# A change to a kernel

A Trainium2 kernel in raw Bass. Each change is traced through the code before it is run; then its result is given, and at the end why.

## The inputs

The reference program's inputs, by name, type and shape:

~~~text
x: float32 [8, 256, 128]
ctx_1024: float32 [8, 256, 128]
L0_attn_W_dkv: float32 [128, 32]
L0_attn_W_uk: float32 [32, 512]
L0_attn_W_uv: float32 [32, 512]
L0_attn_W_dq: float32 [128, 64]
L0_attn_W_uq: float32 [64, 512]
L0_attn_W_qr: float32 [64, 256]
L0_attn_W_kr: float32 [128, 32]
L0_attn_W_out: float32 [512, 128]
L0_attn_idx_wq: float32 [128, 256]
L0_attn_idx_wk: float32 [128, 64]
L0_attn_idx_w: float32 [4]
L0_attn_raw_delta: float32 [16]
L0_ffn_gate_w: float32 [8, 128]
L0_ffn_w1: float32 [8, 128, 512]
L0_ffn_b1: float32 [8, 512]
L0_ffn_w2: float32 [8, 512, 128]
L0_ffn_b2: float32 [8, 128]
~~~

## The kernel

This version passes the check below. Parts that the changes do not touch are left out, as marked.

~~~python
from contextlib import ExitStack
import numpy as np
import concourse.bass as bass
from concourse import mybir
from concourse.mybir import EngineType
ALU = mybir.AluOpType
ACT = mybir.ActivationFunctionType
F32 = mybir.dt.float32
BF16 = mybir.dt.bfloat16
U32 = mybir.dt.uint32
F32R = mybir.dt.float32r
I32 = mybir.dt.int32
AX = mybir.AxisListType.X
NB, L, DM = 8, 256, 128
# ... lines 15 to 18 left out
NE, FF = 8, 512
TQ = 16
NT = L // TQ
T0 = WIN // TQ
SLOTS = TQ * FAR
SW = 96 + 4 * FAR
SCALE = (DH + DR) ** -0.5
EPS = 1e-5
TAKEN = -3.4e38
NS = 20
SCORES_AT = (5.5, 6, 7, 8, 9.5, 10.5, 11.5, 12.5)
LEAD_A, LEAD_C, LEAD_D = 2, 2, 4
def most_tiles(batches):
    return (2 * len(batches) * L + NE * 127) // 128
GROUPS = tuple((b, most_tiles(b)) for b in ((0,), (1, 2), (3, 4), (5, 6)))
DENSE = NB - 1
GROUP_OF = [next(g for g, (b, _) in enumerate(GROUPS) if n in b) for n in range(DENSE)]
FIRST_TILE = [sum(n for _, n in GROUPS[:g]) for g in range(len(GROUPS) + 1)]
TILES = FIRST_TILE[-1]
ALONE = 3
NX, NW, NO, NG = 4, 4, 3, 2
W2_AT, B2_AT = FF + FF // 128, 2 * FF + FF // 128
WB = B2_AT + DM
# ... lines 42 to 47 stand in the diff
    for g, (batches, most) in enumerate(GROUPS):
        for k in range(-2, most + 1):
            here = next(p for p in free if p >= (batches[-1] + 2, FIRST_SLOT))
# ... lines 51 to 66 stand in the diff
    c["ident"] = np.eye(128)
    c["key_no"] = np.stack([p, p % 64, 128 + p % 64], 1)
    def cut(t, n):
        s = np.arange(n)[None, :]
        return np.where(s <= t - WIN, 3e38, np.where(s > t, -1e30 * (1 + s / 256.0), -3e38))
    c["cut_a"] = cut(64 + p[:, None], 128)
    c["cut_b"] = cut(192 + p[:64, None], 192)
    half = DR // 2
    theta = 1.0 / 10000.0 ** (2.0 * np.arange(half) / DR)
    t = p[:, None] + 128 * np.arange(2)[None, :]
    pos = np.stack([t, t + np.maximum(0, t - (WIN - 1)), t], 1)
    ang = pos[..., None] * theta
    fac = np.array([SCALE, SCALE, 1.0])[None, :, None, None]
    two = lambda a, b: np.stack([a, b], 3).reshape(128, -1)
    co, si = np.cos(ang) * fac, np.sin(ang) * fac
    c["cos2"], c["sin2"] = two(co, co), two(si, si)
    c["ssin2"], c["scos2"] = two(-si, si), two(-co, co)
    rank = WIN + np.arange(FAR)
    ar = theta[np.arange(32) % half][:, None] * rank[None, :]
    sg = np.where(np.arange(32) < half, -1.0, 1.0)[:, None]
    z = np.zeros((32, FAR))
    c["rank_a"] = np.concatenate([z, np.cos(ar), sg * np.sin(ar), z])
# ... lines 89 to 95 left out
    def table(f, sc, d):
# ... lines 97 to 99 left out
    for n, sc, d in (("q", scale, dec), ("k", 1 / scale, 1 / dec)):
        c["cos_" + n] = table(np.cos, sc, d).reshape(128, 256)
        c["sin_" + n] = (table(np.sin, sc, d) * sign).reshape(128, 256)
# ... lines 103 to 120 left out
    def __init__(self, sem, per, lead=0):
        self.sem, self.per, self.lead = sem, per, lead
    def at(self, n, k):
        return (n + self.lead) * self.per + k
# ... lines 125 to 141 left out
class Inst:
    def __init__(self, n, par, half):
        self.n, self.par, self.half = n, par, half
        self.first, self.last = (isinstance(n, int) and n == k for k in (0, NB - 1))
C_USES = (("out", "V"), ("keys0", "A"), ("state", "V"), ("keys1", "A"), ("query_dims", "A"), ("queries0", "A"),
          ("scores0", "V"), ("scores1", "V"), ("scores2", "V"), ("scores3", "V"), ("queries1", "A"),
          ("scores4", "V"), ("scores5", "V"), ("scores6", "V"), ("scores7", "V"), ("retained", "V"), ("tokens", "A"))
C_AT = {name: k for k, (name, _) in enumerate(C_USES)}
C_BY = "".join(by for _, by in C_USES)
def build(nc, io, out):
    ctx = ExitStack()
    with ctx:
# ... lines 154 to 158 left out
        cat, parts = {}, []
        at = 0
        for name, a in con.items():
            full = np.zeros((128, a.shape[1]), np.float32)
            full[:a.shape[0]] = a
            parts.append(full)
            cat[name] = (at, at + a.shape[1])
            at += a.shape[1]
        con_dram = nc.inline_tensor(np.concatenate(parts, 1), name="shape_constants").ap()
# ... lines 168 to 231 left out
        r1, r2, rkn = (sb(n, [128, 2, DM]) for n in ("r1", "r2", "rkn"))
        rks, rqs = sb("rks", [128, 2, 4, 4, 32]), sb("rqs", [128, 2, 4, 4, 32])
# ... lines 234 to 242 left out
        before, ones = sb("before", [128, 128], BF16), sb("ones", [128, 128], BF16)
# ... lines 244 to 254 left out
        hs = qall[:, 1 - DENSE % 2, :].rearrange("p (u f c) -> p u f c", u=2, f=4)
        accd, gg = xr[:, 1 - DENSE % 2, :, :], sb("gg", [128, 2, NE])
        ot, gb = sb("ot", [128, NO, DM]), sb("gb", [128, NG, 4, DM])
        fst, fmv, fln = sb("fst", [128, 2, 6]), sb("fmv", [128, 2, 2]), sb("fln", [128, 6, 2])
# ... lines 259 to 297 left out
        c_full = sig("c_full", len(C_USES), 2)
        c_freeA = sig("c_freeA", C_BY.count("A"), 1)
        c_freeV = sig("c_freeV", C_BY.count("V"), 1)
        r_ks, r_qs = sig("r_ks", 2, 1), sig("r_qs", 2, 1)
        r_k, r_q = sig("r_k", 1, 1), sig("r_q", 1, 1)
# ... lines 303 to 306 left out
        r_v = sig("r_v", 4, 1)
        c_x1, c_x2 = sig("c_x1", 1, 1), sig("c_x2", 1, 1)
        c_av = sig("c_av", 2, 2)
        c_ret = sig("c_ret", 2, 1)
        r_full = sig("r_full", 2, 1)
        r_lg, r_ex, r_m, r_place = (sig(n, 1, 1) for n in ("r_lg", "r_ex", "r_m", "r_place"))
        own_vd, own_vf, own_ad = sig("own_vd", 12, 1), sig("own_vf", 6, 1), sig("own_ad", 1, 1)
        f_st, f_rs = sig("f_st", 1, 1), sig("f_rs", 1, 1)
        f_sum, f_root, f_ln, own_gf = sig("f_sum", 1), sig("f_root", 1), sig("f_ln", 2), sig("own_gf", 2)
        d_clear, d_sent = sig("d_clear", 0), sig("d_sent", 64)
        own_vl = sig("own_vl", 5)
        l_slot, own_vs = sig("l_slot", 1), sig("own_vs", 3)
        l_row = sig("l_row", 1)
        d_xs = [sig(f"d_xs{k}", 16) for k in range(NX)]
        d_ys = [sig(f"d_ys{k}", 16) for k in range(NO)]
        d_g = [sig(f"d_g{k}", 64) for k in range(NG)]
        d_wt = [sig(f"d_wt{k}", 16) for k in range(NW)]
        e_first, e_h, e_second, e_out = (sig(n, k) for n, k in (("e_first", 2), ("e_h", 2), ("e_second", 1), ("e_out", 1)))
        own_ve, r_gate, e_ln = sig("own_ve", 0), sig("r_gate", 1), sig("e_ln", 1)
        t_flip, t_xt, t_first, t_h, t_second, t_out = (
            sig(n, 1) for n in ("t_flip", "t_xt", "t_first", "t_h", "t_second", "t_out"))
        def tile_no(g, k):
# ... lines 329 to 335 stand in the diff
                    n = step + k
                    return Inst(n, n % 2, n // 2) if 0 <= n < NB else None
                for s in range(NS):
                    def run(f, at_, k, lead):
                        for own, i in ((at_ + lead, batch(k)), (at_ + lead - NS, batch(k + 1))):
                            if i is not None and own >= 0:
                                if own == 0:
                                    f(-1, i)
                                f(own, i)
# ... lines 345 to 352 stand in the diff
                    run(stage_d, s, -2, LEAD_D)
                    part(0)
                    run(stage_b, s + 0.25, 0, 0)
                    run(stage_a, s + 0.5, 1, LEAD_A)
                    run(stage_c, s + 0.5, -1, LEAD_C)
# ... lines 358 to 363 stand in the diff
                    if (step, s) in GATHER_AT:
# ... lines 365 to 382 stand in the diff
        def _(sp):
            for s_ in d_put + d_out:
                sp.sem_inc(s_.sem, s_.per * s_.lead)
            def load(group, count, pairs):
                for dst, src in pairs:
                    sp.dma_start(dst, src).then_inc(group.sem, 16)
                assert 16 * len(pairs) == count
            at_ = cat["ident"]
            raw = io["raw_delta"].rearrange("(o n) -> o n", o=1)
            load(d_delta, DELTA, (
                (dl[:, 0, 0:16], raw.broadcast_to([128, 16])),
                (dl[:, 0, 16:17], raw.rearrange("o (n k) -> o n k", k=1).broadcast_to([8, 16, 1])),
            ))
            load(d_weights, WEIGHTS, (
                (cst[:, at_[0]:at_[1]], con_dram[:, at_[0]:at_[1]]), (wuq[:, :], io["W_uq"]), (wuk[:, :], io["W_uk"]),
                (wuv[:, :], io["W_uv"]), (wdq[:, :], io["W_dq"]), (gate[:, :], io["gate_w"]),
            ))
            load(d_out_weights, OUT_WEIGHTS, (
                (wqr[:, :], io["W_qr"]), (wout[:, :, :], io["W_out"].rearrange("(c p) n -> p c n", p=128)),
            ))
            sp.dma_start(xn[:, 0, :, :], io["x"][0].rearrange("(t p) d -> p t d", p=128)).then_inc(d_x[0].sem, 16)
            load(d_late, LATE, (
# ... lines 405 to 411 left out
            def stage_a(s, i):
# ... lines 413 to 426 left out
            def stage_b(s, i):
# ... lines 428 to 431 left out
                if s == 3 and i.first:
# ... lines 433 to 438 left out
            def stage_c(s, i):
                pass
            def stage_d(s, i):
                pass
# ... lines 443 to 464 left out
                t = tile_no(g, k)
                sp.wait_ge(t_out.sem, t_out.at(t, 1))
                sp.dma_start(ys_dram[g][128 * k:128 * k + 128, :], ot[:, t % NO, :]).then_inc(d_ys[t % NO].sem, 16)
            def tile_list(g):
                sp.wait_ge(l_row.sem, l_row.at(g, 1))
                for k in range(NW - 1):
                    load_weights(g, k)
                sp.wait_ge(d_sent.sem, d_sent.at(GROUPS[g][0][-1], 64))
                for k in range(NX):
                    load_rows(g, k)
            def tile(g, k, q):
                n = GROUPS[g][1]
                if q == 0:
                    if k >= 0 and k + NW - 1 < n:
                        load_weights(g, k + NW - 1)
                    elif g == ALONE and k + NW - 1 >= n:
                        load_expert(k + NW - 1 - n)
                    if k >= 0 and k + NX < n:
                        load_rows(g, k + NX)
                    if 0 <= k - 1 < n:
                        store(g, k - 1)
            def collect(n):
# ... lines 487 to 492 stand in the diff
            def dense(e):
                if 0 < e and e + NW - 1 < NE:
                    load_expert(e + NW - 1)
# ... lines 496 to 502 stand in the diff
        def _(pool):
            for s_ in (own_ga, g_kv, g_q, g_spl, own_gc, r_k, r_q, r_v):
                pool.sem_inc(s_.sem, s_.per * s_.lead)
            nc.gpsimd.memset(kdn[:, :, 32:96], 0.0).then_inc(s_zero.sem, 1)
            nc.gpsimd.memset(cnm[:, :, :, :], 0.0).then_inc(s_zero.sem, 1)
            nc.gpsimd.memset(high[:, :], 0xFFFFF000).then_inc(s_zero.sem, 1)
            nc.gpsimd.memset(zt, 0.0).then_inc(s_zero.sem, 1)
            pool.wait_ge(s_zero.sem, 4)
            pool.wait_ge(s_rot.sem, 2)
            TT = nc.gpsimd.tensor_tensor
            oa = Own(pool, own_ga)
            oc = Own(pool, own_gc)
            hv = lambda ap: ap.rearrange("p (h a d) -> p h a d", a=2, d=16)
            def stage_a(s, i):
                oa.batch(s, i.n)
                if s == 6:
                    pool.wait_ge(a_soft.sem, a_soft.at(i.n, 3))
                    pool.wait_ge(a_full.sem, a_full.at(i.n - 1, 11))
                    pool.wait_ge(g_spl.sem, g_spl.at(i.n - 1, 5))
                    a = oa.did(TT(ktab[:, :, 32:64], kr[:, :, :], ka[:, :, :], ALU.add))
                    b = oa.did(TT(ktab[:, :, 64:80], kr[:, :, 16:32], ka[:, :, 16:32], ALU.add))
                    b = oa.did(TT(ktab[:, :, 80:96], kr[:, :, 0:16], ka[:, :, 0:16], ALU.add))
# ... lines 525 to 553 left out
                if s == 11:
                    pool.wait_ge(g_kv.sem, g_kv.at(i.n, 1))
                    pool.wait_ge(g_full.sem, g_full.at(i.n - 2, 12))
                    table = ktab[:, :, :].rearrange("p t c -> p (t c)")
                    pool.wait_ge(g_top.sem, g_top.at(i.n, 1))
                    TT(krest[:, :], table, ktop[:, :], ALU.subtract).then_inc(g_spl.sem, 1)
# ... lines 560 to 568 left out
            def stage_b(s, i):
                pass
# ... lines 571 to 579 left out
            def stage_c(s, i):
                oc.batch(s, i.n)
                if s == 0:
                    pool.wait_ge(d_cx[i.par].sem, d_cx[i.par].at(i.half, 32))
                    pool.wait_ge(c_full.sem, c_full.at(i.n - 1, 3))
                    pool.wait_ge(r_q.sem, r_q.at(i.n - 1, 1))
                    rotate(rkn[:, :, :], cn[:, i.par, :, :], "cos_k", "sin_k", r1, r2, r_k)
# ... lines 587 to 592 left out
                if s == 3:
                    pool.wait_ge(c_x1.sem, c_x1.at(i.n, 1))
                    pool.wait_ge(r_k.sem, r_k.at(i.n, 1))
                    rotate(rqn[:, :, :], x1[:, :, :], "cos_q", "sin_q", r1, r2, r_q)
            def stage_d(s, i):
                pass
            def collect(n):
# ... lines 600 to 611 left out
            def tile_list(g):
                if g == 0:
                    pool.wait_ge(d_clear.sem, CLEARED)
                for n in GROUPS[g][0]:
                    pool.wait_ge(l_slot.sem, l_slot.at(n, 1))
                    pool.wait_ge(c_x2.sem, c_x2.at(n, 1))
                    for k in range(2):
                        for t in range(2):
                            nc.gpsimd.indirect_dma_start(
                                xs_dram[g][:, :], bass.IndirectOffsetOnAxis(ap=slot[:, n, 2 * k + t:2 * k + t + 1], axis=0),
                                x2[:, n, t, :], None).then_inc(d_sent.sem, 16)
            def tile(g, k, q):
                pass
            os_ = Own(pool, own_gf)
            def summed(n):
                p = n % 2
                pool.wait_ge(d_g[n % NG].sem, d_g[n % NG].at(n // NG, 64))
                pool.wait_ge(d_out[p].sem, d_out[p].at(n // 2 - 1, 16))
                os_.batch(-1, n)
                a = acc[:, p, :, :]
                rows = gb[:, n % NG, :, :].rearrange("p (r t) d -> p r t d", r=2)
                gates = v8[:, n, :, 0:2].rearrange("p t (r o) -> p r t o", o=1).broadcast_to([128, 2, 2, DM])
# ... lines 634 to 639 stand in the diff
                for t in range(2):
                    nc.gpsimd.tensor_scalar(acc[:, p, t, :], acc[:, p, t, :], fmv[:, t, 0:1], fln[:, 5, t:t + 1],
                                            ALU.subtract, ALU.mult).then_inc(f_ln.sem, 1)
            def dense(e):
# ... lines 644 to 650 stand in the diff
            for s_ in (a_full, g_full, s_full, m_full, c_full, c_av, r_full):
                pe.sem_inc(s_.sem, s_.per * s_.lead)
            MM = nc.tensor.matmul
            ident = C("ident")
            def flip(dst, src, n, lo=0):
                return MM(dst, src, ident[lo:lo + n, lo:lo + n], is_transpose=True, start=True, stop=True)
            pe.wait_ge(d_weights.sem, WEIGHTS)
            for c in range(4):
                last = flip(bG[:, 64 * c:64 * c + 64], wuq[:, 128 * c:128 * c + 128], CQ)
            last.then_inc(w_full.sem, 1)
            for j, w in enumerate((wuk, wuv)):
                for c in range(4):
                    last = flip(bR[:, 32 * (4 * j + c):32 * (4 * j + c) + 32], w[:, 128 * c:128 * c + 128], CKV)
            last.then_inc(w_full.sem, 1)
            flip(bS[0:CQ, 0:128], wdq[:, :], 128)
            flip(bS[:, 128:136], gate[:, :], NE).then_inc(w_full.sem, 1)
            pe.wait_ge(w_free.sem, 3)
            for h in range(NH):
                lo = 64 * (h % 2)
                last = MM((bM, bC)[h % 2][0:CQ, 32 * (h // 2):32 * (h // 2) + 32], wuqT[lo:lo + 64, h // 2, :], wukvT[lo:lo + 64, h // 2, :],
                          start=True, stop=True)
            last.then_inc(w_full.sem, 1)
# ... lines 673 to 685 left out
            def emptied_r():
# ... lines 687 to 694 left out
                if "second" in held:
                    pe.wait_ge(t_out.sem, t_out.at(held["second"], 1))
                held.clear()
            def stage_a(s, i):
# ... lines 699 to 768 left out
            def gather(i, tile):
# ... lines 770 to 783 left out
                for n, (table, kt) in enumerate(products):
                    last = MM(w[0:96, :], table, oh[:, pair % 2, kt, SLOTS * (tile % 2):SLOTS * (tile % 2) + SLOTS],
# ... lines 786 to 831 left out
            def stage_b(s, i):
# ... lines 833 to 836 left out
                if s == int(s):
                    if s < NT:
                        scores(i, s)
                    if T0 <= s + 1 < NT:
                        gather(i, s + 1)
# ... lines 842 to 855 left out
            def stage_c(s, i):
                p = i.par
                def emptied(use, n=i.n):
                    u = C_AT[use]
                    f = c_freeA if C_BY[u] == "A" else c_freeV
                    pe.wait_ge(f.sem, f.at(n, C_BY[:u + 1].count(C_BY[u])))
                def bank(use):
                    u = C_AT[use]
                    emptied(C_USES[u - 1][0], i.n if u >= 1 else i.n - 1)
                    return bC
                full = lambda ins: ins.then_inc(c_full.sem, 1)
# ... lines 867 to 874 left out
                if s in (2, 3):
                    t = s - 2
                    w = bank(f"keys{t}")
                    pe.wait_ge(r_ks.sem, r_ks.at(i.n, 2))
                    for g in range(4):
                        last = flip(w[:, 128 * g:128 * g + 128], rks[:, t, g, :, :].rearrange("p a d -> p (a d)"), 128)
                    full(last)
                if s == 2.5:
                    w = bank("state")
                    full(MM(w[:, 0:128], rkn[:, 0, :], cn[:, p, 0, :], start=True, stop=True))
# ... lines 885 to 927 left out
            def stage_d(s, i):
# ... lines 929 to 935 left out
                if s == 2 and i.n != DENSE:
# ... lines 937 to 944 left out
            def tile_list(g):
                pass
# ... lines 947 to 959 left out
            def first(g, k):
# ... lines 961 to 970 left out
            def second(g, k):
                t = tile_no(g, k)
                pe.wait_ge(t_h.sem, t_h.at(t, 1))
                if g < ALONE:
                    emptied_r()
                    w = bR
                    held["second"] = t
# ... lines 978 to 985 left out
            def tile(g, k, q):
                n = GROUPS[g][1]
                if g < ALONE:
                    if q == 0 and 0 <= k < n:
                        second(g, k)
                    if q == 0 and k + 2 < n:
                        turn_rows(g, k + 2)
                    if q == 1 and 0 <= k + 1 < n:
                        first(g, k + 1)
                else:
                    if q == 0 and 0 <= k + 1 < n:
                        first(g, k + 1)
                    if q == 0 and k + 2 < n:
                        turn_rows(g, k + 2)
                    if q == 1 and 0 <= k < n:
                        second(g, k)
            def dense(e):
# ... lines 1003 to 1008 left out
                        else:
                            pe.wait_ge(e_h.sem, e_h.at(e - 1, half + 1))
                        w = (bH, bG)[half]
                        for f in range(2):
                            lo = 256 * half + 128 * f
                            last = MM(w[:, 256 * f:256 * f + 256], wt[:, t % NW, lo:lo + 128], x2T[:, :], start=True, stop=True)
                        last.then_inc(e_first.sem, 1)
                if e >= 1:
                    u = e - 1
                    t = TILES + u
                    pe.wait_ge(e_h.sem, e_h.at(u, 2))
                    if u < 2:
                        pe.wait_ge(t_out.sem, t_out.at(TILES - 1, 1))
                    else:
                        pe.wait_ge(e_out.sem, e_out.at(u - 2, 1))
                    for r in range(2):
                        for f in range(4):
                            last = MM(bW[u % 2][:, 128 * r:128 * r + 128], hs[:, u % 2, f, 128 * r:128 * r + 128],
                                      wt[:, t % NW, W2_AT + 128 * f:W2_AT + 128 * f + 128], start=(f == 0), stop=(f == 3))
                    last.then_inc(e_second.sem, 1)
            def dense_end():
                pass
            def collect(n):
# ... lines 1032 to 1040 stand in the diff
                act.sem_inc(s_.sem, s_.per * s_.lead)
            AC = nc.scalar.activation
            copy = nc.scalar.copy
            act.wait_ge(d_delta.sem, DELTA)
            AC(dl[:, 1, :], dl[:, 0, :], ACT.Exp, scale=-1.0).then_inc(s_sin.sem, 1)
            act.wait_ge(s_dl.sem, 1)
            AC(dl[:, 4, :], dl[:, 2, :], ACT.Sin).then_inc(s_sin.sem, 1)
            AC(dl[:, 5, :], dl[:, 3, :], ACT.Sin).then_inc(s_sin.sem, 1)
            nc.scalar.preload_act_table_set("natural_log_exp_and_others")
            def empty(k, pairs):
                act.wait_ge(w_full.sem, k)
                for dst, src in pairs:
                    last = copy(dst, src)
                last.then_inc(w_free.sem, 1)
            empty(1, [(wuqT[:, :, :], bG[:, 0:256].rearrange("p (c n) -> p c n", c=4))])
            empty(2, [(wukvT[:, :, :], bR[:, 0:256].rearrange("p (c n) -> p c n", c=8))])
            empty(3, [(wdqT[:, :], bS[0:CQ, 0:128]), (gateT[:, :], bS[:, 128:136])])
            act.wait_ge(w_full.sem, 4)
            heads = absq[:, :].rearrange("q (c j n) -> q j c n", j=2, n=CKV)
            for j in range(2):
                last = AC(heads[:, j, :, :], (bM, bC)[j][0:CQ, 0:128].rearrange("q (c n) -> q c n", c=4), ACT.Copy,
                          scale=SCALE)
            last.then_inc(w_free.sem, 1)
# ... lines 1064 to 1069 left out
            def stage_a(s, i):
# ... lines 1071 to 1131 left out
            def stage_b(s, i):
# ... lines 1133 to 1146 left out
                if 1 <= s <= NT + 1:
# ... lines 1148 to 1154 left out
                    if 2 <= s:
                        t = s - 2
                        if t == 0:
                            act.wait_ge(c_full.sem, c_full.at(i.n - 1, 1))
# ... lines 1159 to 1165 left out
            def stage_c(s, i):
                full = lambda use: act.wait_ge(c_full.sem, c_full.at(i.n, C_AT[use] + 1))
# ... lines 1168 to 1178 left out
                if s in (9, 14):
                    t = s // 14
                    act.wait_ge(c_av.sem, c_av.at(i.n, t + 1))
                    act.wait_ge(c_full.sem, c_full.at(i.n - 1, C_AT["retained"] + 1))
# ... lines 1183 to 1191 left out
                if s == 17:
                    full("tokens")
                    act.wait_ge(r_full.sem, r_full.at(i.n - 1, 1))
                    free(copy(x2T[:, :], bC[:, 0:256]))
            od = Own(act, own_ad)
            def stage_d(s, i):
                if s == 0:
                    act.wait_ge(r_lg.sem, r_lg.at(i.n, 1))
                    AC(ex[:, :, :], lg[:, :, :], ACT.Exp).then_inc(r_ex.sem, 1)
            def tile_list(g):
                pass
            def tile(g, k, q):
                if q == (1 if g < ALONE else 0) and 0 <= k + 1 < GROUPS[g][1]:
                    t = tile_no(g, k + 1)
                    act.wait_ge(t_first.sem, t_first.at(t, 1))
                    if t >= 2:
                        act.wait_ge(t_second.sem, t_second.at(t - 2, 1))
                    w = first_bank(g, t)
                    for f in range(4):
                        last = AC(ht[:, t % 2, f, :], w[:, 128 * f:128 * f + 128], ACT.Relu,
                                  bias=wt[:, t % NW, FF + f:FF + f + 1])
                    last.then_inc(t_h.sem, 1)
# ... lines 1214 to 1219 stand in the diff
                AC(fln[:, 2, :], fln[:, 1, :], ACT.Exp, scale=-0.5).then_inc(f_rs.sem, 1)
            def normed(n):
                pass
            def dense(e):
                if e < NE:
                    if e >= 2:
                        act.wait_ge(e_second.sem, e_second.at(e - 2, 1))
                    t = TILES + e
                    for half in range(2):
                        act.wait_ge(e_first.sem, e_first.at(e, half + 1))
                        w = (bH, bG)[half]
                        for f in range(2):
                            b = FF + 2 * half + f
# ... lines 1233 to 1240 stand in the diff
            for s_ in (own_va, g_top, r_ks, r_qs, top_a, top_b, a_slot, o_ready, g_out, s_max, s_rec, s_nrm, c_freeV, ln_st, own_vc,
                       c_x1, c_x2, r_lg, r_m, r_place, own_vd, own_vf, f_st, ln_root):
                dve.sem_inc(s_.sem, s_.per * s_.lead)
            TT, TS, STT = nc.vector.tensor_tensor, nc.vector.tensor_scalar, nc.vector.scalar_tensor_tensor
            prep = Own(dve, s_prep)
            def link(ins):
                prep.wait(prep.did(ins))
            dve.wait_ge(s_zero.sem, 4)
            nc.vector.memset(rank_t[0:32, :], 1.0)
            dve.wait_ge(s_sin.sem, 1)
            link(TS(dl[:, 2, :], dl[:, 1, :], 1.0, None, ALU.add))
            link(nc.vector.reciprocal(dl[:, 1, :], dl[:, 2, :]))
            link(TS(dl[:, 2, :], dl[:, 1, :], -2 * np.pi, np.pi, ALU.mult, ALU.add))
            link(TS(dl[:, 2, :], dl[:, 2, :], 3.1415925, -3.1415925, ALU.min, ALU.max))
            TS(dl[:, 3, :], dl[:, 1, :], -np.pi, None, ALU.mult).then_inc(s_dl.sem, 1)
            dve.wait_ge(s_sin.sem, 3)
            link(TT(dl[:, 1, :], dl[:, 5, :], dl[:, 5, :], ALU.mult))
            link(TS(dl[:, 0, :], dl[:, 1, :], -2.0, 1.0, ALU.mult, ALU.add))
            link(TS(dl[:, 1, :], dl[:, 4, :], -1.0, None, ALU.mult))
            wide = lambda ap: ap.rearrange("p (g d) -> p g d", d=16)
            cd, sd = (dl[:, k:k + 1, 0:16].broadcast_to([128, 12, 16]) for k in (0, 1))
            rc, rs = (r[:, :, :, :].rearrange("p k t (h d) -> p (k t h) d", d=16) for r in (rot_c, rot_s))
# ... lines 1263 to 1277 left out
            nc.vector.tensor_copy(before[:, :], C("before"))
# ... lines 1279 to 1285 left out
            twice = lambda x: x[:, :, :].rearrange("p t (g o d) -> p (t g) o d", g=4, o=1).broadcast_to([128, 8, 2, 32])
            def split(top, rest, x, done, first):
                mask = high[:, 0:1].rearrange("p (a b c) -> p a b c", a=1, b=1) if len(x.shape) == 4 else high[:, 0:1]
                TT(top.bitcast(U32), x.bitcast(U32), mask.broadcast_to(list(x.shape)), ALU.bitwise_and).then_inc(done.sem, 1)
                dve.wait_ge(done.sem, first)
                TT(rest, x, top, ALU.subtract).then_inc(done.sem, 1)
# ... lines 1292 to 1313 left out
            def stage_a(s, i):
# ... lines 1315 to 1338 left out
            def stage_b(s, i):
# ... lines 1340 to 1384 left out
                for t in range(2):
                    k = own.did(nc.vector.bn_stats(stats[:, t, :], y[:, t, :]))
                own.wait(k)
                settled()
                for t in range(2):
                    k = own.did(nc.vector.bn_aggr(m[:, t, :], stats[:, t, :]))
                own.wait(k)
                TS(ln[:, 0, :], m[:, :, 1], EPS, None, ALU.add).then_inc(done.sem, 1)
            def root(own, ln, done):
                own.wait(own.did(STT(ln[:, 3, :], ln[:, 2, :], -0.5, ln[:, 0, :], ALU.mult, ALU.mult)))
                own.wait(own.did(TT(ln[:, 4, :], ln[:, 3, :], ln[:, 2, :], ALU.mult)))
                STT(ln[:, 5, :], ln[:, 4, :], 1.5, ln[:, 2, :], ALU.add, ALU.mult).then_inc(done.sem, 1)
            def normalise(own, i, k, x, y, m, ln, done):
                root(own, ln, ln_root)
                dve.wait_ge(ln_root.sem, ln_root.at(i.n, k))
                own.did(TS(x[:, 0, :], y[:, 0, :], m[:, 0, 0:1], ln[:, 5, 0:1], ALU.subtract, ALU.mult))
                TS(x[:, 1, :], y[:, 1, :], m[:, 1, 0:1], ln[:, 5, 1:2], ALU.subtract, ALU.mult).then_inc(done.sem, 1)
            def stage_c(s, i):
                p = i.par
                full = lambda use: dve.wait_ge(c_full.sem, c_full.at(i.n, C_AT[use] + 1))
                free = lambda ins: ins.then_inc(c_freeV.sem, 1)
                freed = lambda use: dve.wait_ge(c_freeV.sem, c_freeV.at(i.n, C_BY[:C_AT[use] + 1].count("V")))
# ... lines 1407 to 1423 stand in the diff
                    split(parts[:, :, 0, :, :], parts[:, :, 1, :, :], twice(rqn), r_qs, r_qs.at(i.n, 1))
                if s == 1:
                    dve.wait_ge(ln_rs.sem, ln_rs.at(i.n, 1))
                    normalise(oc, i, 1, x1, y, mv, lnv, c_x1)
                if s == 2.5:
                    full("state")
                    free(TT(st[:, :], bC[:, 0:128], C("carry"), ALU.mult))
                if s in SCORES_AT:
                    u = SCORES_AT.index(s)
                    dve.wait_ge(c_av.sem, c_av.at(i.n, u // 4))
                    full(f"scores{u}")
                    free(TT(sm[:, u % 4, :].rearrange("p (v c) -> p v c", v=4), bC[:, :].rearrange("p (v c) -> p v c", v=4),
                            C("causal").rearrange("p (o c) -> p o c", o=1).broadcast_to([128, 4, 128]), ALU.mult))
                if s == 14.5:
                    full("retained")
                    dve.wait_ge(c_x1.sem, c_x1.at(i.n, 1))
                    free(TT(y[:, :, :], two(bC[:, 0:256]), x1[:, :, :], ALU.add))
                    freed("retained")
                    moments(oc, y, bst, mv, lnv, ln_st)
                if s == 15.5:
                    dve.wait_ge(ln_rs.sem, ln_rs.at(i.n, 2))
                    normalise(oc, i, 2, x2[:, i.n, :, :], y, mv, lnv, c_x2)
# ... lines 1446 to 1448 left out
            def router(i):
# ... lines 1450 to 1466 left out
                if i.n == DENSE:
# ... lines 1468 to 1486 left out
            def stage_d(s, i):
# ... lines 1488 to 1496 left out
                if s == 3 and i.n != DENSE:
# ... lines 1498 to 1504 left out
            def tile_list(g):
                ol.batch(-1, g)
                batches = GROUPS[g][0]
                dve.wait_ge(r_place.sem, r_place.at(batches[-1], 1))
                n = NE * len(batches) * L // 128
                each = lambda ap: ap.rearrange("p (e r) -> p e r", e=NE)
                k = ol.did(TT(each(flag[:, 0:n]), taken[:, :].rearrange("p (e o) -> p e o", o=1).broadcast_to([128, NE, n // NE]),
                              each(C(f"row_start{len(batches)}")), ALU.is_gt))
                ol.wait(k)
                k = ol.did(nc.vector.tensor_tensor_scan(upto[:, 0:n], flag[:, 0:n], flag[:, 0:n], 0.0, ALU.add, ALU.max))
                ol.wait(k)
                ends = each(upto[:, 0:n])[:, :, n // NE - 1]
                k = ol.did(TS(row0[:, 1:NE], ends[:, 0:NE - 1], 128.0, None, ALU.mult))
                ol.wait(k)
                for b in batches:
                    os_.batch(-1, b)
                    base = row0[:, :].rearrange("p (o e) -> p o e", o=1).broadcast_to([128, 2, NE])
                    k = os_.did(TT(place[:, b % 2, :, :], place[:, b % 2, :, :], base, ALU.add))
                    os_.wait(k)
                    k = os_.did(TT(qq[:, :, :].rearrange("p (r t) e -> p r (t e)", r=2),
                                   hm[:, b % 2, :, :, :].rearrange("p r t e -> p r (t e)"),
                                   place[:, b % 2, :, :].rearrange("p (o t) e -> p o (t e)", o=1).broadcast_to([128, 2, 2 * NE]), ALU.mult))
                    os_.wait(k)
                    k = os_.did(nc.vector.tensor_reduce(qs[:, :], qq[:, :, :], AX, ALU.add))
                    os_.wait(k)
                    nc.vector.tensor_copy(slot[:, b, :], qs[:, :]).then_inc(l_slot.sem, 1)
                    dve.wait_ge(l_slot.sem, l_slot.at(b, 1))
                ends_row = each(upto[0:1, 0:n])[:, :, n // NE - 1:n // NE].rearrange("p e o -> p o e")
                k = ol.did(TT(past[:, :, :], ends_row.broadcast_to([1, MOST, NE]),
                              C("tile_row", 1).rearrange("p (t e) -> p t e", e=NE), ALU.is_le))
                ol.wait(k)
                k = ol.did(nc.vector.tensor_reduce(owner[:, :], past[:, :, :], AX, ALU.add))
                ol.wait(k)
                TS(lrow[:, g, :], owner[:, :], NE - 1.0, None, ALU.min).then_inc(l_row.sem, 1)
            def tile(g, k, q):
                n = GROUPS[g][1]
                if q == 1 and k >= -2 and k + 2 < n:
                    t = tile_no(g, k + 2)
                    dve.wait_ge(t_flip.sem, t_flip.at(t, 1))
                    if t >= 2:
                        dve.wait_ge(t_first.sem, t_first.at(t - 2, 1))
                    w = bR[:, 128:256] if g < ALONE else (bS, bM)[t % 2][:, 0:128]
                    nc.vector.tensor_copy(xt[:, t % 2, :], w).then_inc(t_xt.sem, 1)
                if q == 1 and 0 <= k < n:
                    t = tile_no(g, k)
                    dve.wait_ge(t_second.sem, t_second.at(t, 1))
                    if t >= NO:
                        dve.wait_ge(d_ys[t % NO].sem, d_ys[t % NO].at(t // NO - 1, 16))
                    w = (bR if g < ALONE else bW[t % 2])[:, 0:128]
                    TT(ot[:, t % NO, :], w, wt[:, t % NW, B2_AT:], ALU.add).then_inc(t_out.sem, 1)
# ... lines 1555 to 1560 stand in the diff
                of.batch(-1, n)
                moments(of, rows, fst, fmv, fln, f_st)
            def normed(n):
                dve.wait_ge(f_rs.sem, f_rs.at(n, 1))
                root(of, fln, f_root)
            def dense(e):
                if e == 0:
                    dve.wait_ge(r_gate.sem, r_gate.at(0, 1))
                if e < NE:
                    t = TILES + e
                    dve.wait_ge(d_wt[t % NW].sem, d_wt[t % NW].at(t // NW, 16))
                    for r in range(2):
                        before_ = x2[:, DENSE, r, :] if e == 0 else accd[:, r, :]
                        k = oe.did(STT(accd[:, r, :], wt[:, t % NW, B2_AT:], gg[:, r, e:e + 1], before_, ALU.mult, ALU.add))
                    oe.wait(k)
                if e >= 1:
                    u = e - 1
                    dve.wait_ge(e_second.sem, e_second.at(u, 1))
                    for r in range(2):
                        k = oe.did(STT(accd[:, r, :], bW[u % 2][:, 128 * r:128 * r + 128], gg[:, r, u:u + 1], accd[:, r, :], ALU.mult, ALU.add))
                    oe.wait(k)
                    dve.sem_inc(e_out.sem, 1)
            def dense_end():
                dve.wait_ge(f_ln.sem, f_ln.at(DENSE - 1, 2))
                summed_rows(DENSE, accd[:, :, :])
                dve.wait_ge(f_rs.sem, f_rs.at(DENSE, 1))
                root(of, fln, f_root)
# ... lines 1588 to 1594 stand in the diff
_INS = ["x", "ctx_1024"] + ["L0_attn_" + n for n in (
    "W_dkv", "W_uk", "W_uv", "W_dq", "W_uq", "W_qr", "W_kr", "W_out", "idx_wq", "idx_wk", "idx_w", "raw_delta",
)] + ["L0_ffn_gate_w"]
def kernel(**inputs):
    import concourse.bacc as bacc
    from concourse.bass_utils import run_bass_kernel_spmd
    nc = bacc.Bacc("TRN2", target_bir_lowering=False, num_devices=1)
    arrays, io = {}, {}
    for name in _INS:
        a = np.ascontiguousarray(inputs[name])
        arrays["in_" + name] = a
        short = name.replace("L0_attn_", "").replace("L0_ffn_", "").replace("ctx_1024", "ctx")
        io[short] = nc.dram_tensor("in_" + name, a.shape, mybir.dt.from_np(a.dtype), kind="ExternalInput").ap()
    w1, w2, b1, b2 = (np.asarray(inputs["L0_ffn_" + n]) for n in ("w1", "w2", "b1", "b2"))
    packed = np.ascontiguousarray(np.concatenate([
        w1, b1.reshape(NE, 4, 128).transpose(0, 2, 1),
        w2.reshape(NE, 4, 128, DM).transpose(0, 2, 1, 3).reshape(NE, 128, 4 * DM),
        np.broadcast_to(b2[:, None, :], (NE, 128, DM))], axis=2))
    arrays["in_experts"] = packed
    io["experts"] = nc.dram_tensor("in_experts", packed.shape, F32, kind="ExternalInput").ap()
    out = nc.dram_tensor("out", (NB, L, DM), F32, kind="ExternalOutput").ap()
    build(nc, io, out)
    r = run_bass_kernel_spmd(nc, [arrays], core_ids=[0])
    return r.results[0]["out"]
~~~

## The check

Each version is built for the chip and then run in the instruction-level simulator with its race detector on. The run must end, and the outputs must be finite and agree with the reference within bounds. A version can fail by a data race, a semaphore race, a deadlock, NaN or inf, wrong values, a read of memory that it has not written, or a refusal by the build. The simulator fills memory that was never written with NaN and refuses most reads of bytes that still belong to an earlier tile.

## Change 1, to the kernel above

~~~diff
--- before.py
+++ after.py
@@ -42,6 +42,7 @@
 MOST = 16
 TILE_SLOTS = (0, 2, 4, 5, 8, 10, 13, 15, 17)
 LIST_SLOT, FIRST_SLOT = 2, 6
+MEAN_LATE = 8
 END_SLOTS = (0, 1, 2, 3, 7, 8, 9, 9.5, 10, 11, 11.5, 12, 13, 13.5, 14, 15, 15.5, 16, 17, 17.5, 18, 19)
 def plan():
     at, free = {}, [(step, s) for step in range(2, NB) for s in TILE_SLOTS] + [(NB, s) for s in END_SLOTS]
@@ -51,16 +52,16 @@
             free.remove(here)
             at[here] = (g, k)
     ends = {g: here for here, (g, k) in at.items()}
-    gather, first, second = {}, {}, {}
+    gather, first, second, third = {}, {}, {}, {}
     for n in range(DENSE):
         g = GROUP_OF[n]
         if g < ALONE:
             step, s = ends[g]
             s += 2 + 4 * (n - GROUPS[g][0][0])
-            for table, late in ((gather, 0), (first, 3), (second, 4)):
+            for table, late in ((gather, 0), (first, 3), (second, MEAN_LATE), (third, MEAN_LATE + 1)):
                 table[step + (s + late) // NS, (s + late) % NS] = n
-    return at, gather, first, second
-TILE_AT, GATHER_AT, SUM_AT, NORM_AT = plan()
+    return at, gather, first, second, third
+TILE_AT, GATHER_AT, SUM_AT, MEAN_AT, NORM_AT = plan()
 def constants():
     c = {}
     p = np.arange(128)
@@ -329,7 +330,7 @@
             return FIRST_TILE[g] + k
         def first_bank(g, t):
             return bH if g < ALONE else (bH, bG)[t % 2]
-        def program(stage_a, stage_b, stage_c, stage_d, tile_list, tile, collect, summed, normed, dense, dense_end):
+        def program(stage_a, stage_b, stage_c, stage_d, tile_list, tile, collect, summed, means, normed, dense, dense_end):
             listed = {GROUPS[g][0][-1] + 2: g for g in range(len(GROUPS))}
             for step in range(-2, NB + 1):
                 def batch(k):
@@ -345,8 +346,6 @@
                     def part(q):
                         if (step, s) in TILE_AT:
                             tile(*TILE_AT[step, s], q)
-                    if s == LIST_SLOT and step in listed:
-                        tile_list(listed[step])
                     run(stage_a, s, 1, LEAD_A)
                     run(stage_c, s, -1, LEAD_C)
                     run(stage_b, s, 0, 0)
@@ -358,6 +357,8 @@
                     run(stage_d, s + 0.5, -2, LEAD_D)
                     run(stage_b, s + 0.75, 0, 0)
                     part(1)
+                    if s == LIST_SLOT and step in listed:
+                        tile_list(listed[step])
                     if (step, s + 0.5) in TILE_AT:
                         tile(*TILE_AT[step, s + 0.5], 0)
                         tile(*TILE_AT[step, s + 0.5], 1)
@@ -365,18 +366,26 @@
                         collect(GATHER_AT[step, s])
                     if (step, s) in SUM_AT:
                         summed(SUM_AT[step, s])
+                    if (step, s) in MEAN_AT:
+                        means(MEAN_AT[step, s])
                     if (step, s) in NORM_AT:
                         normed(NORM_AT[step, s])
             late = [n for n in range(DENSE) if GROUP_OF[n] == ALONE]
             for e in range(NE + 1):
+                if e == NE:
+                    normed(late[1])
                 dense(e)
                 if e == 1:
                     for n in late:
                         collect(n)
-                if e in (4, 6):
-                    summed(late[e // 2 - 2])
-                if e in (5, 7):
-                    normed(late[e // 2 - 2])
+                if e == 4:
+                    for n in late:
+                        summed(n)
+                if e == 6:
+                    means(late[0])
+                if e == 7:
+                    normed(late[0])
+                    means(late[1])
             dense_end()
         block = ctx.enter_context(nc.Block())
         @block.sync
@@ -487,6 +496,8 @@
                 pass
             def summed(n):
                 pass
+            def means(n):
+                pass
             def normed(n):
                 sp.wait_ge(f_ln.sem, f_ln.at(n, 2))
                 sp.dma_start(out[n].rearrange("(t p) d -> p t d", p=128), acc[:, n % 2, :, :]).then_inc(d_out[n % 2].sem, 16)
@@ -496,7 +507,7 @@
             def dense_end():
                 sp.wait_ge(e_ln.sem, e_ln.at(0, 2))
                 sp.dma_start(out[DENSE].rearrange("(t p) d -> p t d", p=128), accd[:, :, :]).then_inc(d_out[DENSE % 2].sem, 16)
-            program(stage_a, stage_b, stage_c, stage_d, tile_list, tile, collect, summed, normed, dense, dense_end)
+            program(stage_a, stage_b, stage_c, stage_d, tile_list, tile, collect, summed, means, normed, dense, dense_end)
             for s_ in d_out:
                 sp.wait_ge(s_.sem, s_.at(NB // 2 - 1, 16))
         @block.gpsimd
@@ -634,6 +645,8 @@
                 os_.wait(os_.did(TT(rows, rows, gates, ALU.mult)))
                 os_.wait(os_.did(TT(a, rows[:, 0, :, :], rows[:, 1, :, :], ALU.add)))
                 TT(a, a, x2[:, n, :, :], ALU.add).then_inc(f_sum.sem, 1)
+            def means(n):
+                pass
             def normed(n):
                 p = n % 2
                 pool.wait_ge(f_root.sem, f_root.at(n, 1))
@@ -644,7 +657,7 @@
                 pass
             def dense_end():
                 pass
-            program(stage_a, stage_b, stage_c, stage_d, tile_list, tile, collect, summed, normed, dense, dense_end)
+            program(stage_a, stage_b, stage_c, stage_d, tile_list, tile, collect, summed, means, normed, dense, dense_end)
             assert (oa.k, oc.k) == (own_ga.per, own_gc.per), ("own_ga", oa.k, own_ga.per)
         @block.tensor
         def _(pe):
@@ -1032,9 +1045,11 @@
                 pass
             def summed(n):
                 pass
+            def means(n):
+                pass
             def normed(n):
                 pass
-            program(stage_a, stage_b, stage_c, stage_d, tile_list, tile, collect, summed, normed, dense, dense_end)
+            program(stage_a, stage_b, stage_c, stage_d, tile_list, tile, collect, summed, means, normed, dense, dense_end)
         @block.scalar
         def _(act):
             for s_ in (a_free, a_soft, own_aa, s_exp, m_out, c_freeA, c_ret, ln_rs, own_ac, r_ex, own_ad, f_rs):
@@ -1214,6 +1229,8 @@
             def collect(n):
                 pass
             def summed(n):
+                pass
+            def means(n):
                 act.wait_ge(f_st.sem, f_st.at(n, 1))
                 od.batch(-1, n)
                 od.wait(od.did(AC(fln[:, 1, :], fln[:, 0, :], ACT.Ln)))
@@ -1233,8 +1250,8 @@
                             last = AC(hs[:, e % 2, 2 * half + f, :], w[:, 256 * f:256 * f + 256], ACT.Relu, bias=wt[:, t % NW, b:b + 1])
                         last.then_inc(e_h.sem, 1)
             def dense_end():
-                summed(DENSE)
-            program(stage_a, stage_b, stage_c, stage_d, tile_list, tile, collect, summed, normed, dense, dense_end)
+                means(DENSE)
+            program(stage_a, stage_b, stage_c, stage_d, tile_list, tile, collect, summed, means, normed, dense, dense_end)
             assert oa.k == own_aa.per and oc.k == own_ac.per, (oa.k, oc.k)
         @block.vector
         def _(dve):
@@ -1407,17 +1424,16 @@
                 two = lambda ap: ap.rearrange("p (t c) -> p t c", t=2)
                 oc.batch(s, i.n)
                 if s == 0:
+                    dve.wait_ge(r_k.sem, r_k.at(i.n, 1))
+                    dve.wait_ge(c_full.sem, c_full.at(i.n - 1, C_AT["keys1"] + 1))
+                    parts = rks[:, :, :, :, :].rearrange("p t g (a b) d -> p (t g) a b d", a=2)
+                    split(parts[:, :, 0, :, :], parts[:, :, 1, :, :], twice(rkn), r_ks, r_ks.at(i.n, 1))
                     full("out")
                     dve.wait_ge(d_cx[p].sem, d_cx[p].at(i.half, 32))
                     free(TT(y[:, :, :], two(bC[:, 0:256]), xr[:, p, :, :], ALU.add))
                     freed("out")
                     moments(oc, y, bst, mv, lnv, ln_st)
-                if s == 1:
-                    dve.wait_ge(r_k.sem, r_k.at(i.n, 1))
-                    dve.wait_ge(c_full.sem, c_full.at(i.n - 1, C_AT["keys1"] + 1))
-                    parts = rks[:, :, :, :, :].rearrange("p t g (a b) d -> p (t g) a b d", a=2)
-                    split(parts[:, :, 0, :, :], parts[:, :, 1, :, :], twice(rkn), r_ks, r_ks.at(i.n, 1))
-                if s == 4:
+                if s == 3:
                     dve.wait_ge(r_q.sem, r_q.at(i.n, 1))
                     dve.wait_ge(c_full.sem, c_full.at(i.n - 1, C_AT["queries1"] + 1))
                     parts = rqs[:, :, :, :, :].rearrange("p t g (b a) d -> p (t g) a b d", a=2)
@@ -1555,6 +1571,8 @@
             def collect(n):
                 pass
             def summed(n):
+                pass
+            def means(n):
                 dve.wait_ge(f_sum.sem, f_sum.at(n, 1))
                 summed_rows(n, acc[:, n % 2, :, :])
             def summed_rows(n, rows):
@@ -1588,7 +1606,7 @@
                 dve.wait_ge(f_root.sem, f_root.at(DENSE, 1))
                 for r in range(2):
                     TS(accd[:, r, :], accd[:, r, :], fmv[:, r, 0:1], fln[:, 5, r:r + 1], ALU.subtract, ALU.mult).then_inc(e_ln.sem, 1)
-            program(stage_a, stage_b, stage_c, stage_d, tile_list, tile, collect, summed, normed, dense, dense_end)
+            program(stage_a, stage_b, stage_c, stage_d, tile_list, tile, collect, summed, means, normed, dense, dense_end)
             assert ov.k == own_va.per and oc.k == own_vc.per, (ov.k, oc.k)
 WEIGHTS, OUT_WEIGHTS, DELTA, LATE, TABLES = 16 * 6, 16 * 2, 16 * 2, 16 * 5, 16 * 2
 CLEARED = 16 * sum((n + 3) // 4 for _, n in GROUPS)
~~~

### Trace

**Step 1. Inventory of the diff.**
- `MEAN_LATE = 8`, `plan()`: a fourth table. Summing stays 3 slots after the gather, `MEAN_AT` is at +8, `NORM_AT` moves from +4 to +9.
- `program`: `tile_list` moves to after `part(1)` of slot 2. `means` gets its own call. The tail runs both `summed` at e=4, `means(late[0])` at 6, `normed(late[0])` and `means(late[1])` at 7, and `normed(late[1])` before `dense(8)`.
- Sync, Pool, PE: an empty `means`.
- ScalarE: the Ln/Exp on `fln` moves from `summed` to `means`; `dense_end` calls `means(DENSE)`.
- VectorE stage C: the `rks` split moves from s=1 to the start of s=0, the `rqs` split from s=4 to s=3.
- VectorE: the `f_sum` wait and `summed_rows` (writing `fst`, `fmv`, `fln`) move to `means`.

**Step 2. The plan in numbers.** `most_tiles` gives (512+1016)//128 = 11 and (1024+1016)//128 = 15. Group 0 takes 14 places from (2,8) to (3,17). Group 1 takes 18, from (4,8) to (6,5). Group 2 takes 18, from (6,8) to (8,3). Group 3 takes the 18 left, (8,7) to (8,19).

| n | gather | summed | means | normed |
|---|---|---|---|---|
| 0 | (3,19) | (4,2) | (4,7) | (4,8) |
| 1 | (6,7) | (6,10) | (6,15) | (6,16) |
| 2 | (6,11) | (6,14) | (6,19) | (7,0) |
| 3 | (8,5) | (8,8) | (8,13) | (8,14) |
| 4 | (8,9) | (8,12) | (8,17) | (8,18) |

Batches 5 and 6 are in the dense tail. Every key lies inside the loop, so no call is lost.

**Step 3. Does the later `tile_list` come after a tile that needs it?** Group g is listed at step `batches[-1] + 2`, slot 2, and its first tile is at slot 6 or later of that step. The slot 2 tile there belongs to the previous group. The list's input `r_place` is signalled from stage D, and own slot 3 of that batch runs at slot 19 of the step before. Pool's `c_x2` comes from own 15.5, at slot 13.5 of the step before. All engines share the same `program`, so the order moves together. No cycle appears.

**Step 4. The stage C splits.** Vector at own 0 now first waits `r_k.at(i.n, 1)`. Pool makes it at own 0 from `d_cx`, `c_full.at(i.n - 1, 3)` and `r_q.at(i.n - 1, 1)`. None is produced by Vector's own-0 work for this batch. `c_full` of the previous batch's `keys1` is older than that work too. For `rqs` at own 3, Pool needs `c_x1.at(i.n, 1)`, which Vector signals at own 1, and this batch's `r_k`. It then gives `r_q`, for which Vector waits. The old readers are covered by `C_AT["queries1"] + 1`. The splits use `r_ks` and `r_qs`, not the `oc` counter, so the counter numbering is unchanged. These moves hold on the printed lines.

**Step 5. `acc` and `d_out`.** Two sums may now be outstanding, n and n+1, in `acc[:, n % 2]`, so on different halves. `summed(n)` waits `d_out[p].at(n // 2 - 1, 16)`, the store of n−2. `summed(5)` needs out 3, issued at (8,14), and `summed(6)` needs out 4, issued at (8,18). Both precede e=4 in issue order. `f_sum` counts one per batch from one engine, so `means(n)` waiting for n+1 may see a larger count, but never too early. `gb` also has two halves; `collect`'s waits are left out.

**Step 6. `fmv` and `fln`: one copy each.** `fmv` is `[128, 2, 2]` and `fln` is `[128, 6, 2]`, with no parity index. Pool's `normed(n)` reads `fmv[:, t, 0:1]` and `fln[:, 5, t:t + 1]` after `f_root.at(n, 1)`, then increments `f_ln`. Vector's next `moments(of, rows, fst, fmv, fln, f_st)` rewrites `fmv`. What holds that write back until Pool has read? Formerly Pool ran `normed(n)` before `summed(n+1)`, so Vector's wait on `f_sum.at(n+1, 1)` came behind the reads in Pool's FIFO queue. Now Pool runs `summed(n+1)` first, and that wait says nothing of `normed(n)`. Each neighbouring pair needs another chain.

**Step 7. Pair 1, 2.** Pool's reads are at (6,16), the rewrite at (6,19). At (6,18) stage C own 0 of batch 6 runs: Pool's rotation signals `r_k`, for which Vector waits in the same slot. Pool's queue is FIFO, and that signal follows `normed(1)`. The pair is ordered.

**Step 8. Pair 3, 4.** The reads are at (8,14), the rewrite at (8,17). Stage A is finished, so Pool offers little. The route through Sync: its `normed(3)` waits `f_ln.at(3, 2)`, then tile k=9 at slot 15 stores k=8. Vector's tile k=11 at slot 16 waits on `d_ys[t % NO]` for tile t−3, that same store. So the reads precede slot 17's rewrite.

**Step 9. Pair 5, 6.** At e=7 the lines are
`normed(late[0])`
`means(late[1])`
with nothing between. Vector: wait `f_rs.at(5, 1)`, `root`, whose last STT increments `f_root`; then `means(6)` waits `f_sum.at(6, 1)`. That count was reached at e=4, where Pool did both sums. Vector goes on to `bn_stats` into `fst`, then `bn_aggr(m[:, t, :], ...)` into `fmv`. Pool, released by the same `f_root`, is meanwhile executing two `tensor_scalar` instructions that read `fmv` and `fln[:, 5]`. The waits in Vector's path are its own counter `of` and `f_sum`, beside a call of `settled()`. None of the printed ones depends on `f_ln.at(5, 2)`.

**Step 10. Could `settled()` close it?** Its definition is left out. It takes no batch number and is called for `oc` and `of` alike. `dense_end` writes `dve.wait_ge(f_ln.sem, f_ln.at(DENSE - 1, 2))` explicitly before `summed_rows(DENSE, ...)`, the same hazard for the next pair, and the tail's `means(6)` has no such line. The printed lines leave the access open. The Trainium skill's big picture page says engines run in parallel and meet only through semaphores, so queue order on Vector cannot protect Pool's read.

**Step 11. The other `fln` rows.** ScalarE rewrites rows 1 and 2 only after `f_st` of batch 6, which Vector signals after `root(5)` in its FIFO. Row 5 is rewritten after `f_rs(6)` at e=8, and no printed wait there covers Pool's read either. `dense_end` itself is covered by `f_ln` of batch 6.

**Step 12. Weighing.** No deadlock, bad operand or unwritten read was found. The first fault expected is the tail pair: VectorE's `bn_aggr` of batch 6 writes `fmv` with nothing ordering it after GpSimd's normalisation of batch 5. A race detector should report this whatever the timing. Wrong values would need an unlucky overlap and come second. The remaining doubt is the unseen `settled()`.

Verdict before the run: it fails with a data race (chance of passing: 10 in 100).

### Result

The version failed with a data race.

~~~text
RaceCondition: Single-core race (core 0)
WRITE(fmv) without proper synchronization with prior op READ(fmv) which is Pool instruction #449, but this WRITE is only synchronized with Pool instructions through #448.
Prior Instruction I-2238 :  PL TensorScalarPtr wait:S[f_root]>=6 out=[dt.float32@acc_set+256:[[512, 128], [1, 128]]] in=[dt.float32@acc_set+256:[[512, 128], [1, 128]], dt.float32@fmv_set:[[4, 128], [1, 1]], dt.float32@fln_set+10:[[12, 128], [1, 1]]] op0=AluOpType.subtract reverse0=False op1=AluOpType.mult reverse1=False apply_transpose=False is_tensor_scalar_addr=False is_scalar_tensor_tensor=False is_tensor_tensor_scan=False negate_second_output=False  update:S[f_ln]++1
Current Instruction I-13643 : DVE BNStatsAggregate out=[dt.float32@fmv_set:[[4, 128], [1, 2]]] in=[dt.float32@fst_set:[[12, 128], [1, 6]]]  update:S[own_vf]++1
~~~

## Trying a fix

Step 9 found it: `f_root` >= 6 and `acc_set+256` mark `normed(5)`; Pool #449 is its first read of `fmv`, #448 the last add of `summed(6)`. VectorE's `means(n)` must wait for `f_ln` of n-1, as `dense_end` does; there every pair is covered.

~~~diff
--- before.py
+++ after.py
@@ -1574,4 +1574,6 @@
                 pass
             def means(n):
+                if n > 0:
+                    dve.wait_ge(f_ln.sem, f_ln.at(n - 1, 2))
                 dve.wait_ge(f_sum.sem, f_sum.at(n, 1))
                 summed_rows(n, acc[:, n % 2, :, :])
~~~

Both reads of `normed(n-1)` increment `f_ln`, so the count 2n puts them before the rewrites of `fmv` and of row 5 of `fln`. In the plan and in the tail `normed(n-1)` always precedes `means(n)`, so no cycle appears. The next increments of `f_ln` need `f_root` of n, which follows the wait, so no semaphore race is added. What remains is a fault hidden in the last steps or in the left-out lines. Chance of passing: 92 in 100.

The patched version passed the check.

The run confirms that the missing wait on `f_ln` was the only fault the check finds. The patched version was not run on a chip. The patch cures the fault and keeps every line of the change. It gives up the overlap of batch 6's `bn_stats` on VectorE with Pool's last reads of batch 5. A wait on `n - 1` in `summed_rows` would serve `dense_end` too.

## Why change 1 failed

A wait orders only what lies before the increments it counts, and separate engines are ordered only by semaphores; the second half is from the Trainium skill's big picture page. In the passing kernel Pool issued `normed(n)` before `summed(n+1)`, so the `f_sum` wait covered the reads through Pool's queue. A chip could normalise batch 5 with batch 6's mean.

The trace in hindsight. The forecast was right, by the real cause; step 9 decided it, with step 6 supplying the lost protection. Step 6 is too wide in "Now Pool runs `summed(n+1)` first" and "Each neighbouring pair needs another chain": that holds for the pairs 1, 2 and 3, 4 and 5, 6. By the table of step 2 and the tail lines Pool still issues `normed(0)`, `normed(2)` and `normed(4)` before `summed(1)`, `summed(3)` and `summed(5)`, so the `f_sum` wait still covers those three pairs.

Step 3 is false in "The slot 2 tile there belongs to the previous group": that holds at steps 6 and 8, but (2,2) and (4,2) carry no tile, since group 0 runs from (2,8) to (3,17) and group 1 starts at (4,8).

The plan table and the `d_ys` chain of step 8 recount correctly: tiles 49 and 52 share slot 1 of `NO`. Step 10 rested on the left-out `settled()`; the result shows that it does not order this read. The second hazard named in step 11, row 5 of `fln`, likely exists in the failing version; in the patched version the new wait precedes that rewrite too.

To carry over. When a change lets one engine run the next item's producer before the current item's last read, check each single-copy scratch buffer whose reuse was protected only by that producer's semaphore. Run the tail schedule by hand as well as the main loop.
